# A change to a kernel

A Trainium2 kernel in Tile. Each change is traced through the code before it is run; then its result is given, and at the end why.

## The inputs

The reference program's inputs, by name, type and shape:

~~~text
x: float32 [16, 1024, 64]
adj: float32 [16, 1024, 1024]
nodemask: bool [16, 1024]
L0_gnn_weight: float32 [64, 64]
L0_gnn_bias: float32 [64]
L1_gnn_W1: float32 [64, 128]
L1_gnn_b1: float32 [128]
L1_gnn_W2: float32 [128, 64]
L1_gnn_b2: float32 [64]
L2_gnn_W_embed: float32 [64, 128]
L2_gnn_Wl: float32 [3, 128, 128]
L2_gnn_bl: float32 [3, 128]
L2_gnn_W_proj: float32 [128, 64]
L2_gnn_b_proj: float32 [64]
~~~

## The kernel

This version passes the check below. Parts that the changes do not touch are left out, as marked.

~~~python
import heapq
from contextlib import ExitStack
import concourse.bass as bass
import concourse.tile as tile
from concourse import mybir
from concourse.bass import ds
from concourse.masks import make_identity
from concourse._compat import with_exitstack
F32 = mybir.dt.float32
F16 = mybir.dt.float16
BF16 = mybir.dt.bfloat16
I32 = mybir.dt.int32
U16 = mybir.dt.uint16
U8 = mybir.dt.uint8
AF = mybir.ActivationFunctionType
ALU = mybir.AluOpType
AX = mybir.AxisListType
P = 128
EPS = 1e-5
T_THRESH = 10.0
TAUS = (0.25, 0.5, 0.75)
QWEIGHTS = (0.25, 0.5, 0.25)
BIG = 2.0 ** 120
K = 32
KS = (31, 21, 19, 17, 15, 15, 13, 11)
TOPS = (4, 3, 3, 3, 2, 2, 2, 2)
GROUPS = ((0,), (6, 7), (2, 3), (4, 5), (1,))
PACKS = (
# ... lines 29 to 37 left out
FEW = {(t, k): m for pack in PACKS for t, k, m, _ in pack}
ROWS = tuple([FEW.get((t, k), P) for k in range(n)] for t, n in enumerate(KS))
NCLS = K + 2
W = 64
ROUNDS = 5
NEXT = 7
AHEAD = 2
LIVES = 4
STATE = ("nself", "kept", "minus")
LENGTHS = (50.06, 35, 54.5, 19.5, 33)
WORDS, LISTS, BACK = 152.6, 133.2, 178
WORDS_STEPS, LISTS_STEPS, BACK_STEPS = 82.0, 74.0, 181.0
BEFORE = 7.874
AFTER = 1.2
PAIRS = 0.75
MASKS = 0.522
SUMS = 0.5
FIRST = 2
LAG = 8
EARLY = 70.0
LEAD = 12.0
LANDING = 0.5
RANKS = {13: (0, 9), 15: (2, 11), 19: (2, 14), 21: (3, 15), 31: (4, 23)}
NETS = {
# ... lines 62 to 127 left out
ENDS = {
# ... lines 129 to 134 left out
ENDS = {n: [int(c) for c in v] for n, v in ENDS.items()}
def network(n):
    return [tuple(map(int, op.split(","))) for op in NETS[n].split(";")]
# ... lines 138 to 156 left out
):
    nc = tc.nc
    B, N, C = x.shape
    H = w1.shape[1]
    NL = wl.shape[0]
    T = N // P
    HALF = 512
    NH = N // HALF
    TH = T // NH
    Q = len(TAUS)
    R = C + 2
    NONE = N + 1
    CF = 2
    KMAX = max(len(g) * max(KS[t] for t in g) for g in GROUPS)
    const = ctx.enter_context(tc.tile_pool(name="const", bufs=1))
    rows = ctx.enter_context(tc.tile_pool(name="rows", bufs=AHEAD))
    big = ctx.enter_context(tc.tile_pool(name="big", bufs=1))
    tmp = ctx.enter_context(tc.tile_pool(name="tmp", bufs=2))
    srt = ctx.enter_context(tc.tile_pool(name="srt", bufs=1))
    act = ctx.enter_context(tc.tile_pool(name="act", bufs=1))
    small = ctx.enter_context(tc.tile_pool(name="small", bufs=2))
    dram = ctx.enter_context(tc.tile_pool(name="dram", bufs=2, space=bass.MemoryType.DRAM))
    ps = ctx.enter_context(tc.tile_pool(name="ps", bufs=2, space=bass.MemoryType.PSUM))
    ident = const.tile([P, P], F32, name="ident")
    make_identity(nc, ident)
    wide_ident = const.tile([P, 2 * P], F16, name="wide_ident")
# ... lines 183 to 185 left out
    off_diag = const.tile([P, P], F16, name="off_diag")
    nc.vector.tensor_scalar(off_diag, ident, -1.0, 1.0, op0=ALU.mult, op1=ALU.add)
    eps = const.tile([P, 1], F32, name="eps")
    nc.vector.memset(eps, EPS)
    ones = const.tile([P, 1], F32, name="ones")
    nc.vector.memset(ones, 1.0)
    iota = const.tile([P, N], F16, name="iota")
    nc.gpsimd.iota(iota, pattern=[[1, N]], base=0, channel_multiplier=0,
                   allow_small_or_imprecise_dtypes=True)
    tri = const.tile([P, P], F16, name="tri")
# ... lines 196 to 198 left out
    allones = const.tile([P, P], F16, name="allones")
    nc.vector.memset(allones, 1.0)
    pow2 = const.tile([P, T, W + 1], F16, name="pow2")
    nc.vector.memset(pow2[:, :, W:], 1.0)
    for c in range(T):
        for s in range(2):
            half = slice(s * W, (s + 1) * W)
            nc.vector.tensor_scalar(pow2[half, c, :W], ident[half, half], 2.0 ** (7 - 2 * c - s),
                                    None, op0=ALU.mult)
    wordkey = const.tile([P, W], I32, name="wordkey")
    nc.gpsimd.iota(wordkey, pattern=[[-1, W]], base=W - 1, channel_multiplier=0)
    nc.vector.tensor_scalar(wordkey, wordkey, 17, None, op0=ALU.logical_shift_left)
    limit = const.tile([P, T], F32, name="limit")
    for t in range(T):
        for m in sorted(set(ROWS[t]), reverse=True):
            nc.vector.memset(limit[:m, t:t + 1], float(len([r for r in ROWS[t] if r >= m])))
    least = const.tile([P, T], F32, name="least")
# ... lines 216 to 218 left out
    overs = const.tile([P, 2 * B], F32, name="overs")
    own = const.tile([P, T], F32, name="own")
    nc.gpsimd.iota(own, pattern=[[-P, T]], base=-1, channel_multiplier=-1,
                   allow_small_or_imprecise_dtypes=True)
    home = [const.tile([P, T], F32, name=f"home{i}") for i in range(2)]
    for v, k, m in ((home[0], 0, 1), (home[1], 1, 0)):
        nc.gpsimd.iota(v, pattern=[[k, T]], base=0, channel_multiplier=m,
                       allow_small_or_imprecise_dtypes=True)
    empty = const.tile([P, 1], F16, name="empty")
    nc.vector.memset(empty, -float(NONE))
    his = [const.tile([P, T, W + NEXT], F16, name=f"hi{i}") for i in range(2)]
# ... lines 230 to 232 left out
    top = const.tile([P, T, K], F32, name="top")
    nc.vector.memset(top, 0.0)
    flags = const.tile([1, B + 1], I32, name="flags")
    qw = const.tile([P, Q], F32, name="qw")
    ntau = const.tile([P, Q], F32, name="ntau")
    for s, (tau, w) in enumerate(zip(TAUS, QWEIGHTS)):
        nc.vector.memset(qw[:, s:s + 1], w)
        nc.vector.memset(ntau[:, s:s + 1], -tau)
    bigrow = const.tile([1, R], F32, name="bigrow")
    nc.vector.memset(bigrow, BIG)
    nc.vector.memset(bigrow[:, C:], 0.0)
    tables = [dram.tile([N + 2, R], F32, tag=f"table{i}", name="table", bufs=1) for i in range(2)]
# ... lines 245 to 247 left out
    def load(name, shape, src):
        t = const.tile(shape, F32, name=name)
        nc.scalar.dma_start(t, src)
        return t
    w0_sb = const.tile([2 * C, C], F32, name="w0_sb")
    nc.scalar.dma_start(w0_sb[:C, :], w0)
    nc.vector.tensor_copy(w0_sb[C:, :], ident[C:, C:])
    w1_sb = load("w1_sb", [C, H], w1)
    b1_sb = load("b1_sb", [H, 1], b1.unsqueeze(1))
    w2_sb = load("w2_sb", [H, C], w2)
    we_sb = load("we_sb", [C, H], we)
    wl_sb = load("wl_sb", [H, NL, H], wl.rearrange("l i o -> i l o"))
    wp_sb = load("wp_sb", [H, C], wp)
    def centred(v, n):
        m = const.tile([n, 1], F32, name="mean")
        nc.vector.tensor_reduce(m, v, AX.X, ALU.add)
        nc.vector.tensor_scalar(m, m, 1.0 / C, None, op0=ALU.mult)
        nc.vector.tensor_scalar(v, v, m, None, op0=ALU.subtract)
    for v, n in ((w0_sb, 2 * C), (w2_sb, H), (wp_sb, H)):
        centred(v, n)
    NB = 3 * C + NL * H
    S = 3
    bias_f = act.tile([S, NB], F32, tag="hT", name="bias_f")
    for i, v in enumerate((b0, b2, bp)):
        nc.scalar.dma_start(bias_f[:, i * C:(i + 1) * C], v.partition_broadcast(S))
        centred(bias_f[:, i * C:(i + 1) * C], S)
    nc.scalar.dma_start(bias_f[:, 3 * C:], bl.rearrange("l k -> (l k)").partition_broadcast(S))
    bias16 = const.tile([S, NB], BF16, name="bias16")
    piece = act.tile([S, NB], BF16, tag="chan", name="piece")
    for i in range(S):
        nc.vector.tensor_copy(piece, bias_f)
        nc.vector.tensor_tensor(bias_f, bias_f, piece, ALU.subtract)
        if i == 0:
            nc.vector.tensor_scalar(bias16, piece, ident[:S, i:i + 1], None, op0=ALU.mult)
        else:
            nc.vector.scalar_tensor_tensor(bias16, piece, ident[:S, i:i + 1], bias16,
                                           op0=ALU.mult, op1=ALU.add)
    ones16 = const.tile([S, P], BF16, name="ones16")
    nc.vector.memset(ones16, 1.0)
    def add_bias(bank, first, n, times):
        nc.tensor.matmul(bank[:, :times * n], ones16,
                         bias16[:, first:first + n].unsqueeze(1).to_broadcast([S, times, n]),
                         start=True, stop=False)
    mask_u8 = const.tile([B * T, P], U8, name="mask_u8")
    nc.scalar.dma_start(mask_u8, nodemask.rearrange("b (t p) -> (b t) p", p=P))
    mask_f = const.tile([B * T, P], F32, name="mask_f")
    nc.vector.tensor_copy(mask_f, mask_u8)
    mask = const.tile([P, B * T], F32, name="mask")
    pm = ps.tile([P, HALF], F32, tag="mm", name="pm", bufs=2)
    nc.tensor.transpose(pm[:, :B * T], mask_f, ident[:B * T, :B * T])
    nc.vector.tensor_copy(mask, pm[:, :B * T])
    def psum(tag, bufs):
        return ps.tile([P, HALF], F32, tag=tag, name=tag, bufs=bufs)
    def psum_mm():
        return psum("mm", 2)
    def psum_tp():
        return psum("tp", 2)
    def psum_wd():
        return psum("wd", 2)
    def psum_ax():
        return psum("ax", 1)
    def nodes(t):
        return t.rearrange("p (t c) -> p t c", c=C)
    def one(a, b):
        return a[b:b + 1] if isinstance(b, int) else a[ds(b, 1)]
    def to_channels(dst, src):
        for h in range(NH):
            pt = psum_mm()
            for i in range(TH):
                nc.tensor.transpose(pt[:C, i * P:(i + 1) * P], src[:, h * TH + i, :], ident)
            yield 1.5
            nc.scalar.copy(dst[:, h * HALF:(h + 1) * HALF], pt[:C, :])
            yield 1.0
    def aggregate(dst, adjT, src, bank):
        for h in range(NH):
            pa = bank()
            for m in range(T):
                nc.tensor.matmul(pa[:C, :], src[:, m, :], adjT[:, h * TH:(h + 1) * TH, m, :],
                                 start=(m == 0), stop=(m == T - 1))
                yield 1.3
            nc.scalar.copy(dst[:, h * HALF:(h + 1) * HALF], pa[:C, :])
            yield 0.7
    def layernorm(u, y, who, mean=False):
        def col(name):
            return small.tile([P, T], F32, tag=name + who, name=name, bufs=1)
        if mean:
            s = col("ln_s")
            nc.vector.tensor_reduce(s, u, AX.X, ALU.add)
            yield 0.7
            nc.vector.tensor_scalar(s, s, 1.0 / C, None, op0=ALU.mult)
            nc.vector.tensor_tensor(u, u, s.unsqueeze(2).to_broadcast([P, T, C]), ALU.subtract)
            yield 0.9
        sq = act.tile([P, T, C], F32, tag="sq" + who, name="sq")
        nc.scalar.activation(sq, u, AF.Square, scale=C ** -0.5)
        yield 1.2
        v = col("ln_v")
        nc.vector.tensor_reduce(v, sq, AX.X, ALU.add)
        yield 0.8
        sd = col("ln_sd")
        nc.scalar.activation(sd, v, AF.Sqrt, bias=eps)
        yield 1.0
        r = col("ln_r")
        nc.vector.reciprocal(r, sd)
        nc.vector.scalar_tensor_tensor(v, v, EPS, r, op0=ALU.add, op1=ALU.mult)
        nc.vector.scalar_tensor_tensor(v, v, -0.5, r, op0=ALU.mult, op1=ALU.mult)
        nc.vector.scalar_tensor_tensor(r, v, 1.5, r, op0=ALU.add, op1=ALU.mult)
        yield 0.8
        nc.vector.tensor_tensor(y, u, r.unsqueeze(2).to_broadcast([P, T, C]), ALU.mult)
        yield 0.7
    def load_row(b, t):
        a = rows.tile([P, N], F32, tag="adj", name="arow")
        nc.sync.dma_start(a, one(adj, b)[:, t * P:(t + 1) * P, :].rearrange("o p n -> (o p) n"))
        return a
    def load_x(b):
        xt = act.tile([P, T + 1, C], F32, tag="x", name="xt")
        nc.vector.memset(xt[:, 0, :], 0.0)
        nc.sync.dma_start(xt[:, 1:, :], one(x, b).rearrange("o (t p) c -> p (o t) c", p=P))
        return xt
    def transposed(b, block, then):
        ahead = [load_row(b, t) for t in range(AHEAD)]
        yield 4.0
        late = None
        for t in range(T):
            a = ahead[t]
            at = block(t)
            for h in range(NH):
                pt = psum_tp()
                for i in range(TH):
                    j = h * TH + i
                    nc.tensor.transpose(pt[:, i * P:(i + 1) * P], a[:, j * P:(j + 1) * P], ident)
                yield 1.2
                nc.scalar.copy(at[:, h * TH:(h + 1) * TH, :],
                               pt.rearrange("p (i n) -> p i n", n=P))
                yield 0.8
            if t + AHEAD < T:
                ahead.append(load_row(b, t + AHEAD))
            if late:
                yield from late
            late = then(t, a, at)
        yield 1.0
        yield from late
    class Layer0:
        def __init__(self, xt):
            self.xt = xt
            self.ax = act.tile([2 * C, N], F32, tag="ax", name="ax")
        def feed(self, t, at):
            if t % TH == 0:
                self.bank = psum_ax()
            cols = slice((t % TH) * P, (t % TH + 1) * P)
            for m in range(T):
                nc.tensor.matmul(self.bank[:C, cols], self.xt[:, m + 1, :], at[:, m, :],
                                 start=(m == 0), stop=(m == T - 1))
            yield 2.4
            if t % TH == TH - 1:
                h = t // TH
                nc.scalar.copy(self.ax[:C, h * HALF:(h + 1) * HALF], self.bank[:C, :])
                yield 0.7
        def end(self, y):
            for h in range(NH):
                pt = psum_tp()
                for i in range(TH):
                    two = self.xt[:, h * TH + i:h * TH + i + 2, :].rearrange("p t c -> p (t c)")
                    nc.tensor.transpose(pt[:, i * P:(i + 1) * P], two, ident)
                yield 1.0
                nc.scalar.copy(self.ax[C:, h * HALF:(h + 1) * HALF], pt[C:, :])
                yield 0.7
            pz = psum_ax()
            add_bias(pz, 0, C, T)
            for t in range(T):
                nc.tensor.matmul(pz[:, t * C:(t + 1) * C], self.ax[:, t * P:(t + 1) * P], w0_sb,
                                 start=False, stop=(t == T - 1))
                if t % 2:
                    yield 0.7
            yield 1.0
            yield from layernorm(nodes(pz), y, "0")
    def mask_of(b):
        mb = small.tile([P, T], F32, tag="mb", name="mb", bufs=LIVES)
        nc.vector.tensor_copy(mb, mask[:, b * T:(b + 1) * T] if isinstance(b, int)
                              else mask[:, ds(b * T, T)])
        return mb
    def spread(v, n):
        return v.unsqueeze(2).to_broadcast([P, T, n])
    def words_of(st):
# ... lines 431 to 433 left out
        st["mb"] = mask_of(b)
        xt = load_x(b)
        hi = his[b % 2]
        lo = act.tile([P, T, W + 2], F16, tag="lo", name="lo", bufs=2)
        l0 = Layer0(xt)
        if b == 0:
            st["adjT"] = adjT = big.tile([P, T, T, P], F32, tag="adjB", name="adjB")
        else:
            st["adjd"] = adjd = dram.tile([P, T, T, P], F32, tag="adjd", name="adjd", bufs=LIVES)
        def block(t):
            if b == 0:
                return adjT[:, t]
            return big.tile([P, T, P], F32, tag="adjF", name="at", bufs=3)
        def words(t, a, at):
            nb = tmp.tile([P, T, P], F16, tag="nb", name="nb")
            nc.vector.tensor_scalar(nb, at, 0.0, None, op0=ALU.is_gt)
            nc.vector.tensor_tensor(nb[:, t, :], nb[:, t, :], off_diag, ALU.mult)
            if b:
                while "x1 is there" not in state[b - 1]:
                    yield 0.5
                yield from l0.feed(t, at)
                nc.scalar.dma_start(adjd[:, t], at)
            pw = psum_tp()
            for c in range(T):
                half = c // TH
                nc.tensor.matmul(pw[:, half * (W + 1):(half + 1) * (W + 1)], nb[:, c, :],
                                 pow2[:, c, :], start=(c % TH == 0), stop=(c % TH == TH - 1))
            yield 1.0
            nc.scalar.copy(hi[:, t, :W], pw[:, :W])
            nc.scalar.copy(lo[:, t, :], pw[:, W:2 * W + 2])
            yield 0.6
        yield from transposed(b, block, words)
        xc = act.tile([P, T, R], F32, tag="xc", name="xc", bufs=LIVES)
        st["x1"] = xc[:, :, :C]
# ... lines 468 to 475 left out
    def front(st):
# ... lines 477 to 482 left out
        back_to = tmp.tile([P, T, P], F16, tag="perm", name="back_to")
        nc.vector.tensor_tensor(back_to, iota[:, :P].unsqueeze(1).to_broadcast([P, T, P]),
                                spread(part, P), ALU.is_equal)
        in_tile = small.tile([P, T, T], F16, tag="in_tile", name="in_tile", bufs=1)
        nc.vector.tensor_tensor(in_tile, iota[:, :T].unsqueeze(1).to_broadcast([P, T, T]),
                                spread(tile_of, T), ALU.is_equal)
        gone = small.tile([P, T, T, 2], F16, tag="gone8", name="gone8", bufs=1)
# ... lines 490 to 505 left out
    def listing(st, hi, lo):
        def col(name, dt=F32):
            return small.tile([P, T], dt, tag=name, name=name, bufs=LIVES if name in STATE else 1)
# ... lines 509 to 514 left out
        hf, at = col("hf"), col("at")
        both, cnt = hi[:, :, W + 1], hi[:, :, W + 3]
        nc.vector.tensor_copy(hf, h)
        nc.vector.scalar_tensor_tensor(odd, hf, -2.0, deg, op0=ALU.mult, op1=ALU.add)
        nc.vector.scalar_tensor_tensor(both, odd, 1.0, do, op0=ALU.add, op1=ALU.mult)
# ... lines 520 to 531 left out
        eq = act.tile([P, T, NCLS], F16, tag="eq", name="eq")
        nc.vector.tensor_tensor(eq, spread(mc, NCLS), cls, ALU.is_equal)
        below = act.tile([P, T, NCLS], F16, tag="below", name="below")
# ... lines 535 to 555 left out
        def one_hot(t, perm):
            nc.vector.tensor_scalar(perm, iota, rank[:, t:t + 1], None, op0=ALU.is_equal)
        def permuted(t, s, perm):
            pw = pws[s // TH][:, (s % TH) * hn:]
            ws = perm[:, s * P:(s + 1) * P]
            nc.tensor.matmul(pw[:, :hn], ws, hi[:, t, :], start=False, stop=False)
            nc.tensor.matmul(pw[:, :W], ws, lo[:, t, 1:W + 1], start=False,
                             stop=(t == T - 1 and s % TH == TH - 1))
        if st["b"] == 0:
            rooms = [srt.tile([P, TH, N], F16, tag="x", name="perms", bufs=4) for _ in range(NH)]
# ... lines 566 to 570 left out
        else:
            for t in range(T):
                perm = tmp.tile([P, N], F16, tag="perm", name="perm")
# ... lines 574 to 579 left out
        wd = act.tile([P, T, W], F32, tag="wd", name="wd")
        num = small.tile([P, T, NEXT], F32, tag="num", name="num", bufs=1)
        cand = act.tile([P, T, ROUNDS, W], F32, tag="cand", name="cand")
        EXP = 0x7F800000
# ... lines 584 to 590 left out
        for half in halves:
# ... lines 592 to 599 left out
            for r in range(ROUNDS):
# ... lines 601 to 603 left out
                if r + 1 < ROUNDS:
                    bit = act.tile([P, T, W], F32, tag="bit", name="bit")[:, :len(half), :]
# ... lines 606 to 609 left out
            for t in half:
                cur = cand[:, t, :, :].rearrange("p r w -> p (r w)")
                for r in range(TOPS[t]):
                    t8 = top[:, t, r * 8:(r + 1) * 8]
                    nc.vector.max(out=t8, in_=cur)
                    if r + 1 < TOPS[t]:
                        nxt = tmp.tile([P, ROUNDS * W], F32, tag="kw", name="kw")
# ... lines 617 to 620 left out
        at, both, nself, cnt, part, tile_of, last1 = (num[:, :, i] for i in range(NEXT))
# ... lines 622 to 628 left out
        ki = act.tile([P, T, K], I32, tag="bit", name="ki")
        nc.vector.tensor_scalar(ki, top.bitcast(I32), 17, None, op0=ALU.logical_shift_right)
        li = act.tile([P, T, K], F16, tag="li", name="li")
# ... lines 632 to 636 left out
        hit, val = (act.tile([P, T, K], F16, tag=n, name=n) for n in ("hit", "val"))
        st["gone"] = gone = small.tile([P, T, 2], F16, tag="gone", name="gone")
        last = col("last")
        def pick(where, dst):
            nc.vector.tensor_tensor(hit, pos, spread(where, K), ALU.is_equal)
            nc.vector.tensor_tensor(val, li, hit, ALU.mult)
            nc.vector.tensor_reduce(dst, val, AX.X, ALU.add)
# ... lines 644 to 649 left out
        pick_at = act.tile([P, T, K], F16, tag="eq", name="hit2")
        nc.vector.tensor_tensor(pick_at, pos, spread(at, K), ALU.is_equal)
        val2 = act.tile([P, T, K], F16, tag="below", name="val2")
# ... lines 653 to 661 left out
        st["idx"] = idx = act.tile([P, T, K], I32, tag="idx", name="idx", bufs=2)
# ... lines 663 to 671 left out
        st["packed"] = packed = small.tile([P, len(PACKS)], I32, tag="packed", name="packed")
# ... lines 673 to 680 left out
    def group(g):
        n = max(KS[t] for t in GROUPS[g])
        lo, hi = RANKS[n]
        return GROUPS[g], n, lo, hi + 1 - lo
    def slots(g, buf, a, e):
        tiles, n, _, _ = group(g)
        return buf[:, :len(tiles) * n * R].rearrange("p (k t c) -> p t k c", k=n, c=R)[:, :, a:e, :]
    def packs_of(g):
        return [q for q, pack in enumerate(PACKS)
                if pack and g == min(h for h, tiles in enumerate(GROUPS) for p in pack if p[0] in tiles)]
    def shares_of(g):
        found = {}
        for q, pack in enumerate(PACKS):
            for t, k, m, first in pack:
                if t in GROUPS[g]:
                    found.setdefault((t, m, first, q // 2), []).append((q, k))
        return [(t, m, first, v[0][0], [k for _, k in v])
                for (t, m, first, _), v in sorted(found.items())]
    def gathered(st, g):
        tiles, n, _, _ = group(g)
# ... lines 701 to 703 left out
        st["g", g] = buf = srt.tile([P, KMAX * R], F32, tag="x", name="g", bufs=4)
        def gather(dst, index):
            nc.gpsimd.indirect_dma_start(
                out=dst, out_offset=None, in_=st["table"],
                in_offset=bass.IndirectOffsetOnAxis(ap=index, axis=0))
        whole = [(i, t, k) for i, t in enumerate(tiles) for k in range(n)
                 if k < len(ROWS[t]) and ROWS[t][k] == P]
        for j, (i, t, k) in enumerate(whole):
            if j == FIRST:
                for q in packs_of(g):
                    if q % 2 == 0:
                        st["stage", q // 2] = small.tile([P, 2 if PACKS[q + 1] else 1, R], F32,
# ... lines 716 to 733 left out
    def masked(st, g):
        tiles, n, lo, kw = group(g)
        nt = len(tiles)
        if "m" not in st:
            st["m"] = small.tile([P, T], F32, tag="m", name="m")
        cnt = st["m"][:, tiles[0]:tiles[0] + nt]
        hit = tmp.tile([P, nt, n, 2], F32, tag="hits", name="hits")
        bias = tmp.tile([P, nt, n], F32, tag="bias", name="bias")
# ... lines 742 to 756 left out
        npos = small.tile([P, nt, Q], F32, tag="npos", name="npos")
# ... lines 758 to 760 left out
        if g == len(GROUPS) - 1:
            low = small.tile([P, T], F32, tag="low", name="low", bufs=1)
# ... lines 763 to 765 left out
        hat = tmp.tile([P, nt, Q, kw], F32, tag="hat", name="hat")
# ... lines 767 to 773 left out
    def quantiles(st, g):
        tiles, n, lo, kw = group(g)
# ... lines 776 to 778 left out
        bufs = st["g", g], srt.tile([P, KMAX * R], F32, tag="y", name="s", bufs=2)
        def box(buf, first, run, step, count):
            v = buf[:, first * nt * R:]
            dims = [[step * nt * R, count]] if count > 1 else []
            dims += [[R, run * nt]] if run * nt > 1 else []
            return bass.AP(tensor=v.tensor, offset=v.offset,
                           ap=[list(v.ap[0])] + dims + [[1, C]])
        for mode, a, b, d, run, sa, sb, sd, count in network(n):
# ... lines 787 to 791 left out
        w = tmp.tile([P, nt, kw], F32, tag="w", name="w")
# ... lines 793 to 795 left out
    def summed(st, g):
        tiles, n, lo, kw = group(g)
        nt = len(tiles)
        while ("sorted", g) not in st:
            yield 0.5
        bufs, w = st["sorted", g]
        at = ENDS[n]
        pa = ps.tile([P, 2 * C], F32, tag="agg", name="pa", bufs=1)
        step = 2 // nt
        runs = sorted(range(0, kw, step), key=lambda k: -max(at[k:k + step]))
        for j, k in enumerate(sorted(runs, key=lambda k: k + step > kw)):
            e = min(k + step, kw)
            for r in range(k, e):
                for i in range(nt):
                    nc.scalar.activation(slots(g, bufs[0], lo + r, lo + r + 1)[:, i, 0, :C],
                                         slots(g, bufs[at[r]], lo + r, lo + r + 1)[:, i, 0, :C],
                                         AF.Identity, scale=w[:, i, r:r + 1])
            rows_ = bufs[0][:, (lo + k) * nt * R:(lo + e) * nt * R]
            nc.tensor.matmul(pa[:, :(e - k) * nt * C], ident,
                             rows_.rearrange("p (k c) -> p k c", c=R)[:, :, :C],
                             start=(j == 0), stop=(j == len(runs) - 1))
# ... lines 817 to 820 left out
        if "ag" not in st:
            st["ag"] = act.tile([P, T, C], F32, tag="ag", name="ag", bufs=1)
        ag = st["ag"][:, tiles[0]:tiles[0] + nt, :].rearrange("p t c -> p (t c)")
        if nt == 1:
            half = tmp.tile([P, C], F32, tag="hits", name="half")
            nc.scalar.copy(half, pa[:, :C])
            nc.vector.tensor_tensor(ag, half, pa[:, C:], ALU.add)
        else:
            nc.scalar.copy(ag, pa)
        yield 1.0
        st["sums"] = st.get("sums", 0) + 1
    def to_nodes(dst, st):
        ag = st["ag"]
        pieces = act.tile([P, S, T, C], BF16, tag="msg", name="pieces")
        for i in range(S):
            nc.scalar.copy(pieces[:, i], ag)
            yield 0.8
            if i + 1 < S:
                nc.vector.tensor_tensor(ag, ag, pieces[:, i], ALU.subtract)
                yield 0.8
        st["moved"] = True
        banks = [psum_mm() for _ in range(NH)]
        for s in range(T):
            ones_at = tmp.tile([P, N], BF16, tag="ones_at", name="ones_at", bufs=2)
            if st["b"] == B - 1 and s % 3:
                nc.vector.tensor_scalar(ones_at, iota, st["minus"][:, s:s + 1], 0.0,
                                        op0=ALU.add, op1=ALU.is_equal)
            else:
                nc.scalar.activation(ones_at, iota, AF.Abs, bias=st["minus"][:, s:s + 1])
                nc.scalar.activation(ones_at, ones_at, AF.Relu, bias=1.0, scale=-1.0)
            yield 1.9
            for h, bank in enumerate(banks):
                for i in range(S):
                    nc.tensor.matmul(bank[:C, :], pieces[:, i, s, :],
                                     ones_at[:, h * HALF:(h + 1) * HALF],
                                     start=(s == 0 and i == 0), stop=False)
            yield 1.7
        for h, bank in enumerate(banks):
            for i in range(TH):
                nc.tensor.matmul(bank[:C, i * P:(i + 1) * P], st["x1"][:, h * TH + i, :], ident,
                                 start=False, stop=(i == TH - 1))
            yield 1.2
            nc.scalar.copy(dst[:, h * HALF:(h + 1) * HALF], bank[:C, :])
        yield 1.0
    def sort(a, b, n):
        k = 2
        while k <= n:
            h = k // 2
            va, vb = (v.rearrange("p (b k) -> p b k", k=k) for v in (a, b))
            lo, hi = va[:, :, :h], va[:, :, h:][:, :, ::-1]
            nc.vector.tensor_tensor(vb[:, :, :h], lo, hi, ALU.min)
            nc.vector.tensor_tensor(vb[:, :, h:][:, :, ::-1], lo, hi, ALU.max)
            a, b = b, a
            j = h // 2
            while j:
                va, vb = (v.rearrange("p (b two j) -> p b two j", two=2, j=j) for v in (a, b))
                nc.vector.tensor_tensor(vb[:, :, 0], va[:, :, 0], va[:, :, 1], ALU.min)
                nc.vector.tensor_tensor(vb[:, :, 1], va[:, :, 0], va[:, :, 1], ALU.max)
                a, b = b, a
                j //= 2
            k *= 2
        return a, b
    def wide(name):
        return srt.tile([P, CF * N], F32, tag="x", name=name, bufs=4)
    def run(steps):
        for _ in steps:
            pass
    def general(b):
        xt = load_x(b)
        st = {"b": b, "mb": mask_of(b)}
        removed = dram.tile([N, N], F16, tag="removed", name="removed", bufs=1)
        keys = dram.tile([N, N], F16, tag="keys", name="keys", bufs=1)
        adjT = big.tile([P, T, T, P], F32, tag="adjB", name="adjB")
        l0 = Layer0(xt)
        def positions(t, a, at):
            def col(name, dt=F32):
                return small.tile([P, 1], dt, tag="g" + name, name=name)
            nb = tmp.tile([P, N], F16, tag="nb", name="nb")
# ... lines 899 to 901 left out
            cum = tmp.tile([P, N], F16, tag="perm", name="cum")
# ... lines 903 to 916 left out
            e = tmp.tile([P, N], F16, tag="e", name="e", bufs=1)
            nc.vector.tensor_scalar(e, cum, r1, None, op0=ALU.is_equal)
            nc.vector.scalar_tensor_tensor(e, cum, r2, e, op0=ALU.is_equal, op1=ALU.max)
            nc.sync.dma_start(removed[t * P:(t + 1) * P, :], e)
            nc.vector.tensor_tensor(dg, dg, ident16, ALU.add)
            nc.sync.dma_start(keys[t * P:(t + 1) * P, :], nb)
            yield from l0.feed(t, at)
        st["adjT"] = adjT
        run(transposed(b, lambda t: adjT[:, t], positions))
        xc = act.tile([P, T, R], F32, tag="xc", name="xc", bufs=LIVES)
        st["x1"] = xc[:, :, :C]
        run(l0.end(st["x1"]))
        xT = act.tile([C, N], F32, tag="chan", name="x1T")
        run(to_channels(xT, st["x1"]))
        xrow = dram.tile([C, N], F32, tag="xrow", name="xrow", bufs=1)
        nc.sync.dma_start(xrow, xT)
        st["agg"] = act.tile([P, T, C], F32, tag="x3", name="agg")
        with tc.For_i(0, T, 1) as t:
            nb = tmp.tile([P, N], F16, tag="nb", name="nb")
            nc.sync.dma_start(nb, keys[ds(t * P, P), :])
            e = tmp.tile([P, N], F16, tag="e", name="e", bufs=1)
            nc.sync.dma_start(e, removed[ds(t * P, P), :])
            eT = tmp.tile([P, T, P], F16, tag="perm", name="eT")
            nc.sync.dma_start(eT, removed[:, ds(t * P, P)].rearrange("(m p) n -> p m n", p=P))
            for h in range(NH):
                pr = psum_mm()
                cols = slice(h * HALF, (h + 1) * HALF)
                nc.tensor.matmul(pr, ident16, e[:, cols], start=True, stop=False)
                for i in range(TH):
                    nc.tensor.matmul(pr[:, i * P:(i + 1) * P], eT[:, h * TH + i, :], ident16,
                                     start=False, stop=(i == TH - 1))
                nc.vector.scalar_tensor_tensor(nb[:, cols], pr, 0.0, nb[:, cols],
                                               op0=ALU.is_equal, op1=ALU.mult)
            m = small.tile([P, 1], F32, tag="gm", name="gm")
            nc.vector.tensor_reduce(m, nb, AX.X, ALU.add)
            npos = small.tile([P, Q], F32, tag="gnpos", name="gnpos")
# ... lines 953 to 956 left out
            for s in range(Q):
                hat = act.tile([P, N], F32, tag="msg", name="ghat")
                nc.scalar.activation(d, iota, AF.Abs, bias=npos[:, s:s + 1])
                nc.scalar.activation(hat if s else w, d, AF.Relu, bias=qw[:, s:s + 1],
                                     scale=-QWEIGHTS[s])
                if s:
                    nc.vector.tensor_tensor(w, w, hat, ALU.add)
            with tc.For_i(0, C, CF) as c:
                g = wide("xb")
                gc = g.rearrange("p (c n) -> p c n", n=N)
                nc.sync.dma_start(gc, xrow[ds(c, CF), :].partition_broadcast(P))
                s = wide("sb")
                nc.vector.memset(s, BIG)
# ... lines 970 to 975 left out
                ag = small.tile([P, CF], F32, tag="gag", name="gag")
# ... lines 977 to 980 left out
    def back(st):
        b, x1 = st["b"], st["x1"]
        while "words" in st and (st.get("sums", 0) < len(GROUPS) or "done" not in st["before"]):
            yield 0.5
        if "adjT" not in st:
            st["adjT"] = big.tile([P, T, T, P], F32, tag="adjB", name="adjB")
            nc.sync.dma_start(st["adjT"], st["adjd"])
            yield LANDING
        adjT = st["adjT"]
        mb = spread(st["mb"], C)
        def wide_u(name):
            return act.tile([P, T, C], F32, tag="u", name=name)
        def residual(src, w_sb, first, base, y):
            py = psum_mm()
            add_bias(py, first, C, T)
            for t in range(T):
                nc.tensor.matmul(py[:, t * C:(t + 1) * C], src[:, t * P:(t + 1) * P], w_sb,
                                 start=False, stop=(t == T - 1))
                if t % 2:
                    yield 1.0
            yield 1.0
            u = wide_u("u")
            nc.vector.tensor_tensor(u, nodes(py), mb, ALU.mult)
            yield 0.7
            nc.vector.tensor_tensor(u, u, base, ALU.add)
            yield 0.7
            yield from layernorm(u, y, "b")
        def node_tile(name, tag):
            return act.tile([P, T, C], F32, tag=tag, name=name)
        def chan(name):
            return act.tile([C, N], F32, tag="chan", name=name)
        oT = chan("oT")
        if "agg" in st:
            o = wide_u("o")
            nc.vector.tensor_tensor(o, x1, st["agg"], ALU.add)
            yield 0.7
            yield from to_channels(oT, o)
        else:
            yield from to_nodes(oT, st)
        hT = act.tile([H, N], F32, tag="hT", name="hT")
        for h in range(NH):
            cols = slice(h * HALF, (h + 1) * HALF)
            ph = psum_mm()
            nc.tensor.matmul(ph, w1_sb, oT[:, cols], start=True, stop=True)
            yield 1.3
            nc.scalar.activation(hT[:, cols], ph, AF.Relu, bias=b1_sb)
            yield 0.7
        x2 = node_tile("x2", "x2")
        yield from residual(hT, w2_sb, C, x1, x2)
        x2T = chan("x2T")
        yield from to_channels(x2T, x2)
        hT = act.tile([H, N], F32, tag="hT", name="h0T")
        for h in range(NH):
            cols = slice(h * HALF, (h + 1) * HALF)
            ph = psum_mm()
            nc.tensor.matmul(ph, we_sb, x2T[:, cols], start=True, stop=True)
            yield 1.3
            nc.scalar.copy(hT[:, cols], ph)
            yield 0.7
        for l in range(NL):
            msg = act.tile([P, T, H], F32, tag="msg", name="msg")
            for h in range(NH):
                pg = psum_mm()
                add_bias(pg, 3 * C + l * H, H, TH)
                for i in range(TH):
                    n0 = (h * TH + i) * P
                    nc.tensor.matmul(pg[:, i * H:(i + 1) * H], hT[:, n0:n0 + P], wl_sb[:, l, :],
                                     start=False, stop=(i == TH - 1))
                    yield 0.7
                nc.scalar.copy(msg[:, h * TH:(h + 1) * TH, :],
                               pg.rearrange("p (i k) -> p i k", k=H))
                yield 1.0
            hT = act.tile([H, N], F32, tag="hT", name="hlT")
            for h in range(NH):
                cols = slice(h * HALF, (h + 1) * HALF)
                pg = psum_mm()
                for m in range(T):
                    nc.tensor.matmul(pg, msg[:, m, :], adjT[:, h * TH:(h + 1) * TH, m, :],
                                     start=(m == 0), stop=(m == T - 1))
                    yield 1.3
                nc.scalar.activation(hT[:, cols], pg, AF.Relu)
                yield 0.7
        x3 = node_tile("x3", "x3")
        yield from residual(hT, wp_sb, 2 * C, x2, x3)
        tT = chan("tT")
        yield from aggregate(tT, adjT, x3, psum_mm)
        pt = psum_mm()
        for t in range(T):
            nc.tensor.transpose(pt[:, t * C:(t + 1) * C], tT[:, t * P:(t + 1) * P], ident[:C, :C])
        yield 2.0
        u = wide_u("u3")
        nc.vector.scalar_tensor_tensor(u, nodes(pt), 0.5, x3, op0=ALU.is_gt, op1=ALU.add)
        yield 0.7
        y = node_tile("y", "x2")
        yield from layernorm(u, y, "b", mean=True)
        nc.sync.dma_start(one(out, b).rearrange("o (t p) c -> p (o t) c", p=P), y)
        st["done"] = True
        yield 1.0
    G = len(GROUPS)
    period = float(sum(LENGTHS))
    def start(q):
        return (q // G) * period + sum(LENGTHS[:q % G])
    state = [{"b": b, "before": {"done": True}} for b in range(B)]
    for b in range(1, B):
        state[b]["before"] = state[b - 1]
    queue = []
    def add(t, steps, stretch=1.0):
        heapq.heappush(queue, (t, len(queue) + add.n, steps, stretch))
        add.n += 1000
    add.n = 0
    for b in range(B):
# ... lines 1092 to 1095 left out
        for g in range(G):
# ... lines 1097 to 1100 left out
            add(start(q - 2), gathered(st, g), (start(q - 1) - start(q - 2)) / (many + 1))
            half = (start(q) - start(q - 1)) * (PAIRS if len(GROUPS[g]) > 1 else MASKS)
            add(start(q) - half, masked(st, g), 0.9 * half / (1.5 + 0.4 * count + 2.1 * len(GROUPS[g])))
            n = max(KS[t] for t in GROUPS[g])
            cost = 0.2 + sum((len(GROUPS[g]) * x[4] * x[8] * C + 151) / 960 for x in network(n))
# ... lines 1106 to 1114 left out
    for i in range(2):
        nc.tensor.matmul(pf, ones, overs[:, i * B:(i + 1) * B], start=(i == 0), stop=(i == 1))
    nc.vector.tensor_copy(flags[:, :B], pf)
    total = const.tile([1, 1], F32, name="total")
# ... lines 1119 to 1126 left out
_INS = ['x', 'adj', 'nodemask', 'L0_gnn_weight', 'L0_gnn_bias', 'L1_gnn_W1', 'L1_gnn_b1',
        'L1_gnn_W2', 'L1_gnn_b2', 'L2_gnn_W_embed', 'L2_gnn_Wl', 'L2_gnn_bl',
        'L2_gnn_W_proj', 'L2_gnn_b_proj']
def kernel(**inputs):
# ... lines 1131 to 1137 left out
    for name in _INS:
# ... lines 1139 to 1142 left out
        args.append(nc.dram_tensor(f"in_{name}_dram", a.shape, _mybir.dt.from_np(a.dtype), kind="ExternalInput").ap())
    shape = _np.asarray(inputs['x']).shape
    args.append(nc.dram_tensor("out_0_dram", shape, _mybir.dt.float32, kind="ExternalOutput").ap())
# ... lines 1146 to 1150 left out
~~~

## The check

Each version is built for the chip and then run in the instruction-level simulator with its race detector on. The run must end, and the outputs must be finite and agree with the reference within bounds. A version can fail by a data race, a semaphore race, a deadlock, NaN or inf, wrong values, a read of memory that it has not written, or a refusal by the build. The simulator fills memory that was never written with NaN and refuses most reads of bytes that still belong to an earlier tile. Tile gives a tile its slot at its first write; tiles of one tag take their slots in the order in which the code first writes them, while other ready work may be reordered; a deadlock over slots is found when the kernel is built. The race detector takes semaphore waits and drains, with what follows from them, as order. Queue order serves between TensorE's matmuls and transposes, except in the row-tile case below; on another engine it does not order a compute instruction's write after an earlier compute instruction's read, whatever the distance. It also counts as data races, when nothing orders them, two engines on one PSUM bank and 32-partition quadrant, reads included; two matmuls from different row tiles of one tiling mode into one bank and quadrant; and two Pool instructions in which different Q7 cores both read or both write the same 16 partitions, the cores being counted from each operand's start partition. A wait on an engine's compute instruction covers its earlier compute instructions. Most reads of SBUF or PSUM bytes last written under another tensor's name are refused, padding included.

## Change 1, to the kernel above

~~~diff
--- before.py
+++ after.py
@@ -250,12 +250,17 @@
         nc.scalar.dma_start(t, src)
         return t
     w0_sb = const.tile([2 * C, C], F32, name="w0_sb")
-    nc.scalar.dma_start(w0_sb[:C, :], w0)
-    nc.vector.tensor_copy(w0_sb[C:, :], ident[C:, C:])
-    w1_sb = load("w1_sb", [C, H], w1)
+    self_sb = const.tile([2 * C, C], F32, name="self_sb")
+    w1_sb = const.tile([2 * C, H], F32, name="w1_sb")
+    for h in range(2):
+        half = slice(h * C, (h + 1) * C)
+        nc.scalar.dma_start(w0_sb[half, :], w0)
+        nc.vector.tensor_copy(self_sb[half, :], ident[half, half])
+        nc.scalar.dma_start(w1_sb[half, :], w1)
     b1_sb = load("b1_sb", [H, 1], b1.unsqueeze(1))
     w2_sb = load("w2_sb", [H, C], w2)
-    we_sb = load("we_sb", [C, H], we)
+    we_sb = act.tile([C, H], F32, tag="x2", name="we_sb")
+    nc.scalar.dma_start(we_sb, we)
     wl_sb = load("wl_sb", [H, NL, H], wl.rearrange("l i o -> i l o"))
     wp_sb = load("wp_sb", [H, C], wp)
     def centred(v, n):
@@ -263,7 +268,7 @@
         nc.vector.tensor_reduce(m, v, AX.X, ALU.add)
         nc.vector.tensor_scalar(m, m, 1.0 / C, None, op0=ALU.mult)
         nc.vector.tensor_scalar(v, v, m, None, op0=ALU.subtract)
-    for v, n in ((w0_sb, 2 * C), (w2_sb, H), (wp_sb, H)):
+    for v, n in ((w0_sb, 2 * C), (self_sb, 2 * C), (w2_sb, H), (wp_sb, H)):
         centred(v, n)
     NB = 3 * C + NL * H
     S = 3
@@ -284,6 +289,21 @@
                                            op0=ALU.mult, op1=ALU.add)
     ones16 = const.tile([S, P], BF16, name="ones16")
     nc.vector.memset(ones16, 1.0)
+    weT = act.tile([H, C], F32, tag="x3", name="weT")
+    pe = ps.tile([P, HALF], F32, tag="mm", name="pe", bufs=2)
+    nc.tensor.transpose(pe[:, :C], we_sb, ident[:C, :C])
+    nc.vector.tensor_copy(weT, pe[:, :C])
+    centred(weT, H)
+    share16 = act.tile([S, P], BF16, tag="u", name="share16")
+    nc.vector.memset(share16, 1.0 / C)
+    wel_sb = const.tile([2 * C, H], F32, name="wel_sb")
+    pe = ps.tile([P, HALF], F32, tag="mm", name="pe", bufs=2)
+    for h in range(2):
+        half = slice(h * C, (h + 1) * C)
+        nc.tensor.matmul(pe[half, :H], share16[:, half], bias16[:, 3 * C:3 * C + H],
+                         start=True, stop=False)
+        nc.tensor.matmul(pe[half, :H], weT, wl_sb[:, 0, :], start=False, stop=True)
+    nc.vector.tensor_copy(wel_sb, pe[:, :H])
     def add_bias(bank, first, n, times):
         nc.tensor.matmul(bank[:, :times * n], ones16,
                          bias16[:, first:first + n].unsqueeze(1).to_broadcast([S, times, n]),
@@ -310,23 +330,26 @@
         return t.rearrange("p (t c) -> p t c", c=C)
     def one(a, b):
         return a[b:b + 1] if isinstance(b, int) else a[ds(b, 1)]
+    def rows_of(t, h):
+        return t[h * C:(h + 1) * C]
     def to_channels(dst, src):
-        for h in range(NH):
-            pt = psum_mm()
-            for i in range(TH):
-                nc.tensor.transpose(pt[:C, i * P:(i + 1) * P], src[:, h * TH + i, :], ident)
-            yield 1.5
-            nc.scalar.copy(dst[:, h * HALF:(h + 1) * HALF], pt[:C, :])
-            yield 1.0
-    def aggregate(dst, adjT, src, bank):
-        for h in range(NH):
-            pa = bank()
-            for m in range(T):
-                nc.tensor.matmul(pa[:C, :], src[:, m, :], adjT[:, h * TH:(h + 1) * TH, m, :],
+        pt = psum_mm()
+        for i in range(TH):
+            for h in range(NH):
+                nc.tensor.matmul(rows_of(pt, h)[:, i * P:(i + 1) * P], src[:, h * TH + i, :], ident,
+                                 start=True, stop=True)
+        yield 1.5
+        nc.scalar.copy(dst, pt)
+        yield 1.0
+    def aggregate(dst, adjT, src, bank, tiles):
+        pa = bank()
+        for m in range(T):
+            for h in range(NH):
+                nc.tensor.matmul(rows_of(pa, h), src[:, m, :], adjT[:, tiles[h], m, :],
                                  start=(m == 0), stop=(m == T - 1))
-                yield 1.3
-            nc.scalar.copy(dst[:, h * HALF:(h + 1) * HALF], pa[:C, :])
-            yield 0.7
+            yield 1.3
+        nc.scalar.copy(dst, pa)
+        yield 0.7
     def layernorm(u, y, who, mean=False):
         def col(name):
             return small.tile([P, T], F32, tag=name + who, name=name, bufs=1)
@@ -359,9 +382,8 @@
         nc.sync.dma_start(a, one(adj, b)[:, t * P:(t + 1) * P, :].rearrange("o p n -> (o p) n"))
         return a
     def load_x(b):
-        xt = act.tile([P, T + 1, C], F32, tag="x", name="xt")
-        nc.vector.memset(xt[:, 0, :], 0.0)
-        nc.sync.dma_start(xt[:, 1:, :], one(x, b).rearrange("o (t p) c -> p (o t) c", p=P))
+        xt = act.tile([P, T, C], F32, tag="x", name="xt")
+        nc.sync.dma_start(xt, one(x, b).rearrange("o (t p) c -> p (o t) c", p=P))
         return xt
     def transposed(b, block, then):
         ahead = [load_row(b, t) for t in range(AHEAD)]
@@ -395,27 +417,29 @@
                 self.bank = psum_ax()
             cols = slice((t % TH) * P, (t % TH + 1) * P)
             for m in range(T):
-                nc.tensor.matmul(self.bank[:C, cols], self.xt[:, m + 1, :], at[:, m, :],
-                                 start=(m == 0), stop=(m == T - 1))
-            yield 2.4
+                nc.tensor.matmul(rows_of(self.bank, m % 2)[:, cols], self.xt[:, m, :], at[:, m, :],
+                                 start=(m < 2), stop=(m >= T - 2))
+            yield 1.6
             if t % TH == TH - 1:
                 h = t // TH
-                nc.scalar.copy(self.ax[:C, h * HALF:(h + 1) * HALF], self.bank[:C, :])
+                nc.scalar.copy(self.ax[:, h * HALF:(h + 1) * HALF], self.bank)
                 yield 0.7
         def end(self, y):
-            for h in range(NH):
-                pt = psum_tp()
-                for i in range(TH):
-                    two = self.xt[:, h * TH + i:h * TH + i + 2, :].rearrange("p t c -> p (t c)")
-                    nc.tensor.transpose(pt[:, i * P:(i + 1) * P], two, ident)
-                yield 1.0
-                nc.scalar.copy(self.ax[C:, h * HALF:(h + 1) * HALF], pt[C:, :])
-                yield 0.7
+            pt = psum_tp()
+            for i in range(TH):
+                two = self.xt[:, 2 * i:2 * i + 2, :].rearrange("p t c -> p (t c)")
+                nc.tensor.transpose(pt[:, i * P:(i + 1) * P], two, ident)
+            yield 1.0
+            xT = act.tile([2 * C, HALF], F32, tag="xT", name="xT")
+            nc.scalar.copy(xT, pt)
+            yield 0.7
             pz = psum_ax()
             add_bias(pz, 0, C, T)
             for t in range(T):
-                nc.tensor.matmul(pz[:, t * C:(t + 1) * C], self.ax[:, t * P:(t + 1) * P], w0_sb,
-                                 start=False, stop=(t == T - 1))
+                pzt = pz[:, t * C:(t + 1) * C]
+                nc.tensor.matmul(pzt, self.ax[:, t * P:(t + 1) * P], w0_sb, start=False, stop=False)
+                nc.tensor.matmul(pzt, rows_of(xT, t % 2)[:, t // 2 * P:(t // 2 + 1) * P],
+                                 rows_of(self_sb, t % 2), start=False, stop=(t == T - 1))
                 if t % 2:
                     yield 0.7
             yield 1.0
@@ -839,7 +863,7 @@
                 nc.vector.tensor_tensor(ag, ag, pieces[:, i], ALU.subtract)
                 yield 0.8
         st["moved"] = True
-        banks = [psum_mm() for _ in range(NH)]
+        bank = psum_mm()
         for s in range(T):
             ones_at = tmp.tile([P, N], BF16, tag="ones_at", name="ones_at", bufs=2)
             if st["b"] == B - 1 and s % 3:
@@ -849,18 +873,19 @@
                 nc.scalar.activation(ones_at, iota, AF.Abs, bias=st["minus"][:, s:s + 1])
                 nc.scalar.activation(ones_at, ones_at, AF.Relu, bias=1.0, scale=-1.0)
             yield 1.9
-            for h, bank in enumerate(banks):
-                for i in range(S):
-                    nc.tensor.matmul(bank[:C, :], pieces[:, i, s, :],
+            for i in range(S):
+                for h in range(NH):
+                    nc.tensor.matmul(rows_of(bank, h), pieces[:, i, s, :],
                                      ones_at[:, h * HALF:(h + 1) * HALF],
                                      start=(s == 0 and i == 0), stop=False)
             yield 1.7
-        for h, bank in enumerate(banks):
-            for i in range(TH):
-                nc.tensor.matmul(bank[:C, i * P:(i + 1) * P], st["x1"][:, h * TH + i, :], ident,
+        for i in range(TH):
+            for h in range(NH):
+                nc.tensor.matmul(rows_of(bank, h)[:, i * P:(i + 1) * P],
+                                 st["x1"][:, h * TH + i, :], ident,
                                  start=False, stop=(i == TH - 1))
-            yield 1.2
-            nc.scalar.copy(dst[:, h * HALF:(h + 1) * HALF], bank[:C, :])
+        yield 1.5
+        nc.scalar.copy(dst, bank)
         yield 1.0
     def sort(a, b, n):
         k = 2
@@ -926,10 +951,11 @@
         xc = act.tile([P, T, R], F32, tag="xc", name="xc", bufs=LIVES)
         st["x1"] = xc[:, :, :C]
         run(l0.end(st["x1"]))
-        xT = act.tile([C, N], F32, tag="chan", name="x1T")
+        xT = act.tile([2 * C, HALF], F32, tag="chan", name="x1T")
         run(to_channels(xT, st["x1"]))
         xrow = dram.tile([C, N], F32, tag="xrow", name="xrow", bufs=1)
-        nc.sync.dma_start(xrow, xT)
+        for h in range(NH):
+            nc.sync.dma_start(xrow[:, h * HALF:(h + 1) * HALF], rows_of(xT, h))
         st["agg"] = act.tile([P, T, C], F32, tag="x3", name="agg")
         with tc.For_i(0, T, 1) as t:
             nb = tmp.tile([P, N], F16, tag="nb", name="nb")
@@ -1008,7 +1034,7 @@
         def node_tile(name, tag):
             return act.tile([P, T, C], F32, tag=tag, name=name)
         def chan(name):
-            return act.tile([C, N], F32, tag="chan", name=name)
+            return act.tile([2 * C, HALF], F32, tag="chan", name=name)
         oT = chan("oT")
         if "agg" in st:
             o = wide_u("o")
@@ -1021,23 +1047,26 @@
         for h in range(NH):
             cols = slice(h * HALF, (h + 1) * HALF)
             ph = psum_mm()
-            nc.tensor.matmul(ph, w1_sb, oT[:, cols], start=True, stop=True)
+            nc.tensor.matmul(ph, rows_of(w1_sb, h), rows_of(oT, h), start=True, stop=True)
             yield 1.3
             nc.scalar.activation(hT[:, cols], ph, AF.Relu, bias=b1_sb)
             yield 0.7
         x2 = node_tile("x2", "x2")
         yield from residual(hT, w2_sb, C, x1, x2)
-        x2T = chan("x2T")
-        yield from to_channels(x2T, x2)
+        x2p = act.tile([P, T, C], F32, tag="msg", name="x2p")
+        nc.scalar.activation(x2p, x2, AF.Identity, bias=ones)
+        yield 1.0
+        gT = chan("gT")
+        yield from aggregate(gT, adjT, x2p, psum_mm,
+                             [slice(h * TH, (h + 1) * TH) for h in range(NH)])
         hT = act.tile([H, N], F32, tag="hT", name="h0T")
         for h in range(NH):
-            cols = slice(h * HALF, (h + 1) * HALF)
             ph = psum_mm()
-            nc.tensor.matmul(ph, we_sb, x2T[:, cols], start=True, stop=True)
+            nc.tensor.matmul(ph, rows_of(wel_sb, h), rows_of(gT, h), start=True, stop=True)
             yield 1.3
-            nc.scalar.copy(hT[:, cols], ph)
+            nc.scalar.activation(hT[:, h * HALF:(h + 1) * HALF], ph, AF.Relu)
             yield 0.7
-        for l in range(NL):
+        for l in range(1, NL):
             msg = act.tile([P, T, H], F32, tag="msg", name="msg")
             for h in range(NH):
                 pg = psum_mm()
@@ -1063,10 +1092,10 @@
         x3 = node_tile("x3", "x3")
         yield from residual(hT, wp_sb, 2 * C, x2, x3)
         tT = chan("tT")
-        yield from aggregate(tT, adjT, x3, psum_mm)
+        yield from aggregate(tT, adjT, x3, psum_mm, [slice(h, T, NH) for h in range(NH)])
         pt = psum_mm()
-        for t in range(T):
-            nc.tensor.transpose(pt[:, t * C:(t + 1) * C], tT[:, t * P:(t + 1) * P], ident[:C, :C])
+        for i in range(TH):
+            nc.tensor.transpose(pt[:, i * P:(i + 1) * P], tT[:, i * P:(i + 1) * P], ident)
         yield 2.0
         u = wide_u("u3")
         nc.vector.scalar_tensor_tensor(u, nodes(pt), 0.5, x3, op0=ALU.is_gt, op1=ALU.add)
~~~

### Trace

1. Hunks in order. Sizes: `pow2` uses `W = 64` halves and `2*C` partitions are used, so C = 64, H = 128, T = 8, N = 1024, NH = 2, TH = 4.
- Weights: `w0_sb` holds w0 twice; new `self_sb` [128,64]; `w1_sb` doubled to [128,128]; `we_sb` moves to act tag "x2".
- `centred` also on `self_sb`.
- New `weT` (tag "x3"), `share16` (tag "u"), `wel_sb`, two `pe` tiles of tag "mm".
- `rows_of`; `to_channels` and `aggregate` use one bank, halves on partitions 0-63 and 64-127.
- `load_x`: zero tile dropped, xt [P,8,64].
- `Layer0.feed`: even and odd m in separate partition halves; `end`: one transpose bank, new tag "xT", two matmuls per t into `pz`.
- `to_nodes`: one "mm" bank.
- `general`: x1T [128,512], two DMAs into `xrow`.
- `chan` [128,512]; `back`: layer 0 folded through `x2p` (tag "msg"), `gT`, `wel_sb`; l from 1; strided aggregate, four final transposes.

2. Setup slots. `we_sb` is read by one transpose, `weT` by `centred` and two matmuls, `share16` by two matmuls; all finish before `x2`, `x3`, `u` are first written in `back`. Does `centred` block on the "mean" tag (bufs 1)? Each `m` is last read within its own call, so the next gets the slot. `self_sb[half, :]` is written for both halves from `ident[half, half]` on the same partitions, before `centred` reads all 128.

3. `wel_sb`. `pe[:, :C]` is the transpose of [64,128], shape [128,64]. For h = 0: `share16[:, 0:64]` [3,64] times `bias16[:, 192:320]` gives bl0/64 on 64 partitions, `start=True`; then `weT` [128,64] times `wl_sb[:, 0, :]` adds. For h = 1 the output is partitions 64-127, quadrants 2 and 3, so its start clears no bits of the h = 0 group. All operands start at partition 0: one row tile. Algebra: `centred(weT, H)` makes each row of weT sum to zero over c, so `(x2+1)·wel = x2·we_c·wl0 + 0 + (Σx2/64)·bl + bl`. The output of the layernorm has zero channel mean provided its input does; `w2_sb`, the biases and x1 are centred, so Σx2 ≈ 0 and x2·we_c = x2·we. The fold reproduces adj·(x2·we·wl0 + bl0).

4. `feed`, t = 0: m = 0 starts partitions 0-63, columns 0:128; m = 1 starts 64-127; m = 2..7 add alternately; stops at m = 6, 7. At t = 1 the starts clear bits over the bank, but columns 0:128 are finished and keep their data. At t = 3 the copy reads all 128 × 512, all written. `ax` then holds even sums above odd sums, and the doubled `w0_sb` adds them in the contraction. Operands `xt[:, m, :]` and `at` span 128 partitions; only the column tile differs, which is allowed in one bank.

5. `end`, transposes. i = 0..3 take tiles 2i and 2i+1 as [128,128]; `pt` partitions 0-63 hold tile 2i, 64-127 tile 2i+1. `xT` is written whole by `nc.scalar.copy(xT, pt)` before its reads. For t = 5, `rows_of(xT, 1)[:, 256:384]` is tile 2·2+1 = 5: indices agree.

6. `end`, matmuls into `pz` (the single "ax" bank, 128 partitions × 512). Order on TensorE:
- `add_bias`: K = 3, start, sets bits on all columns.
- t = 0: A0, `ax[:, 0:128]` × `w0_sb`, K = 128, columns 0:64. B0, `rows_of(xT, 0)` × `rows_of(self_sb, 0)`, K = 64, rows 0-63, M = 128.
- t = 1: A1, K = 128, columns 64:128. B1, `rows_of(xT, 1)` × `rows_of(self_sb, 1)`, K = 64, operands start at partition 64, M = 128.
- t = 7: A7, then B7 from rows 64-127, columns 448:512.

B0 and B1 have the same shape, 64 rows × 128 columns, hence one tiling mode, at row positions 0 and 64. Both write all four quadrants of the bank of `pz`. Does anything order them? The Trainium skill, page "PSUM — Partial Sum Buffer", states that different row tiles may not access one bank at the same time, that software must synchronise them, and that disjoint columns in the same bank and quadrant still collide.

7. Candidates for an order between B0 and B1. A1 stands between them, but only in the queue, and the check says queue order serves between TensorE instructions except across row tiles. Tile gives two TensorE instructions queue order only and names this very case as the exception to its bank safety; both writes go to one tile `pz`. A wait by B1 on another engine would order it only if that engine was itself ordered after B0. B1 reads `xT` and `self_sb`; `xT` comes from the one scalar copy that B0 already needed. A1 reads `ax`, copied before B0 as well. The `yield 0.7` comes after odd t and emits no wait of its own; between t = 0 and t = 1 there is not even a yield. No semaphore follows from B0 to B1, and the pair is a race by the stated rule. The old loop used only K = 128 operands. `end` is called in the printed `general`; its call in `words_of` is in lines left out, but x1 has no other printed producer, so layer 0 of batch 0 meets it.

8. `to_channels`: each matmul has start and stop, K = 128, output [64,128] at partition 0 or 64; eight of them fill the bank before `nc.scalar.copy(dst, pt)`. `aggregate`: two groups in different quadrants, each started at m = 0; the moving operand has 4 × 128 = 512 columns. With `slice(h, T, NH)`, half h column block i is tile 2i+h; the transpose of `tT[:, i*128:...]` puts tile 2i at columns 128i and tile 2i+1 at 128i+64, which is `nodes(pt)` order.

9. `to_nodes`: at s = 0, i = 0 both h start their own quadrants; all later matmuls add. Operands are K = 128. In `back`, `rows_of(w1_sb, h)` × `rows_of(oT, h)` and the `wel_sb` pair are row tiles 0 and 64 as well, but each h takes a fresh `ph = psum_mm()`; a reuse of a slot follows the scalar activation that read it. Those are separated.

10. Tag "msg" (bufs 1): `pieces` is last read in `to_nodes`, `x2p` in `aggregate`, then `msg` for l ≥ 1; no cycle in the printed lines. Space: "xT" adds 2048 B, `self_sb` 256, `wel_sb` 512; "chan" falls from 4096 to 2048, `we_sb` leaves const (512), xt loses 256: net about zero. Lines of front, gathered, general, kernel, masked, positions, quantiles, summed, to_nodes and words_of are left out and not relied on.

11. Weighing. Shapes, accumulation flags, slots and algebra hold. The fault found is B0 against B1 in `Layer0.end`: row tiles 0 and 64 of one mode into the bank of `pz` with no wait, on every schedule, in the first batch. The doubt is whether the full-array matmul between them is taken as a separation; no stated rule gives it that role. The forecast is a data race.

Verdict before the run: it fails with a data race (chance of passing: 17 in 100).

### Result

The version failed with a data race.

~~~text
PsumBankConflict: PSUM bank conflict (core 0): PE WRITE(ax_817) and the earlier PE WRITE(ax_817) both use PSUM bank 6, partitions 0-31, and nothing orders them: the earlier instruction is PE instruction #564 and engine PE is only synchronized with PE instructions through #560. PSUM collision: two Tensor Engine matmuls from different row tiles (stationary operands at SBUF partitions 0 and 64, tiling mode 64x128) write the same PSUM bank quadrant (partitions 0-127 and 0-127) without ordering. The PE array runs different row tiles of one tiling mode concurrently; on trn2 this is NRT error 1004 (PSUM_COLLISION) at 4 or more fp32 columns per matmul and silently wrong sums at 1-2 columns.
Prior Instruction I-820 :  PE Matmult wait:S[Activation_49]>=37 out=[dt.float32@ax_817_set:[[512, 128], [1, 64]]] in=[dt.float32@self_sb_189_set:[[64, 64], [1, 64]], dt.float32@xT_812_set:[[512, 64], [1, 128]]] start_tensor_calc=False stop_tensor_calc=False tile_size=(64, 128) tile_position=(0, 0) 
Current Instruction I-822 :  PE Matmult out=[dt.float32@ax_817_set+64:[[512, 128], [1, 64]]] in=[dt.float32@self_sb_189_set+4096:[[64, 64], [1, 64]], dt.float32@xT_812_set+32768:[[512, 64], [1, 128]]] start_tensor_calc=False stop_tensor_calc=False tile_size=(64, 128) tile_position=(64, 0) 
~~~

## Trying a fix

Steps 6 and 7 found it: I-820 is B0 and I-822, at `ax_817_set+64`, is B1, in 64x128 tiles at rows 0 and 64, bank 6; PE #564 is unordered. One 128-row matmul per pair, with block-diagonal `self_sb`, keeps the paired `xT` and removes both row tiles.

~~~diff
--- before.py
+++ after.py
@@ -251,10 +251,10 @@
         return t
     w0_sb = const.tile([2 * C, C], F32, name="w0_sb")
-    self_sb = const.tile([2 * C, C], F32, name="self_sb")
+    self_sb = const.tile([2 * C, 2 * C], F32, name="self_sb")
+    nc.vector.tensor_copy(self_sb, ident)
     w1_sb = const.tile([2 * C, H], F32, name="w1_sb")
     for h in range(2):
         half = slice(h * C, (h + 1) * C)
         nc.scalar.dma_start(w0_sb[half, :], w0)
-        nc.vector.tensor_copy(self_sb[half, :], ident[half, half])
         nc.scalar.dma_start(w1_sb[half, :], w1)
     b1_sb = load("b1_sb", [H, 1], b1.unsqueeze(1))
@@ -269,5 +269,6 @@
         nc.vector.tensor_scalar(m, m, 1.0 / C, None, op0=ALU.mult)
         nc.vector.tensor_scalar(v, v, m, None, op0=ALU.subtract)
-    for v, n in ((w0_sb, 2 * C), (self_sb, 2 * C), (w2_sb, H), (wp_sb, H)):
+    for v, n in ((w0_sb, 2 * C), (self_sb[:, :C], 2 * C), (self_sb[:, C:], 2 * C),
+                 (w2_sb, H), (wp_sb, H)):
         centred(v, n)
     NB = 3 * C + NL * H
@@ -311,5 +312,5 @@
     mask_u8 = const.tile([B * T, P], U8, name="mask_u8")
     nc.scalar.dma_start(mask_u8, nodemask.rearrange("b (t p) -> (b t) p", p=P))
-    mask_f = const.tile([B * T, P], F32, name="mask_f")
+    mask_f = act.tile([B * T, P], F32, tag="x2", name="mask_f")
     nc.vector.tensor_copy(mask_f, mask_u8)
     mask = const.tile([P, B * T], F32, name="mask")
@@ -437,9 +438,10 @@
             add_bias(pz, 0, C, T)
             for t in range(T):
-                pzt = pz[:, t * C:(t + 1) * C]
-                nc.tensor.matmul(pzt, self.ax[:, t * P:(t + 1) * P], w0_sb, start=False, stop=False)
-                nc.tensor.matmul(pzt, rows_of(xT, t % 2)[:, t // 2 * P:(t // 2 + 1) * P],
-                                 rows_of(self_sb, t % 2), start=False, stop=(t == T - 1))
+                nc.tensor.matmul(pz[:, t * C:(t + 1) * C], self.ax[:, t * P:(t + 1) * P], w0_sb,
+                                 start=False, stop=False)
                 if t % 2:
+                    nc.tensor.matmul(pz[:, (t - 1) * C:(t + 1) * C],
+                                     xT[:, t // 2 * P:(t // 2 + 1) * P], self_sb,
+                                     start=False, stop=(t == T - 1))
                     yield 0.7
             yield 1.0
~~~

Every self matmul now spans 128 rows; centred diagonal blocks and zero blocks give each tile its own 64 columns. `self_sb` grows by 256 bytes per partition, while moving the setup-only `mask_f` to tag `x2` frees 512 from const. The printed `w1_sb` and `wel_sb` row tiles use separate banks. A later fault hidden by the early race is the main doubt, with a left-out use of `mask_f` a lesser one; a pass is likely. Chance of passing: 77 in 100.

The patched version passed the check.

The pass confirms that the row-tile race is gone and that no second fault shows in this check; the patched version was not run on a chip. The patch cures the fault: no two row tiles write `pz`. It gives up the separate 64-row matmuls and multiplies zero blocks of `self_sb`. The move of `mask_f` touches no matmul into `pz`, and no run tested whether it was needed.

## Why change 1 failed

The deciding rule stands in the message and in the Trainium skill, page "PSUM — Partial Sum Buffer": different row tiles of one tiling mode may not write one bank and quadrant at once, and software must order them. Before the change this loop contracted over 128 partitions, so queue order served there. A chip may be exposed too: at 64 columns that page gives error 1004 when such writes overlap; whether these two do, with A1 between them, was not run.

The trace in hindsight. Steps 6 and 7 decided it. Step 10 is false in its list of left-out code: `to_nodes` is printed whole, and `listing`, which has lines left out, is not named. This did not bear on the verdict. The result settles the doubt of step 11: the full-array matmul between the two is not taken as a separation. Step 7 rested on left-out lines for the call of `end` in `words_of`, so the words "not relied on" in step 10 do not hold for that function; the message does not name the batch or the caller. The trace named no second fault, and the run of the patched version showed none. The code closed in steps 3, 4, 8 and 9, and the use of tag "msg" in step 10, stands unchanged in the patched version, the `w1_sb` and `wel_sb` row-tile pairs included.

To carry over. When a change slices matmul operands so that two matmuls of one tile size run in different row tiles, here at partitions 0 and 64, check whether both write one PSUM bank on a common quadrant with nothing but queue order between them. For the race detector, disjoint columns and a full-array matmul in between do not order them.
